# Reordering the ScalarE and VectorE step bodies of the software-pipelined conv block

A Trainium2 kernel in raw Bass, reviewed for correctness before it was run.

## The reference

~~~python
import numpy as np
import jax
import jax.numpy as jnp
def _softmax(x, axis=-1):
    return jax.nn.softmax(x, axis=axis)
def _gelu(x):
    return jax.nn.gelu(x, approximate=True)
def _silu(x):
    return jax.nn.silu(x)
def _sigmoid(x):
    return jax.nn.sigmoid(x)
def _layernorm(x, axis=-1, eps=1e-5):
    m = jnp.mean(x, axis=axis, keepdims=True)
    v = jnp.var(x, axis=axis, keepdims=True)
    return (x - m) / jnp.sqrt(v + eps)
def _scatter_add(tgt, idx, src, axis=0):
    return tgt.at[idx].add(src)
def _segment_sum(src, seg, n):
    return jax.ops.segment_sum(src, seg, n)
kernel_name = 'mk_conv_seq_d1_conv_nchw128_a1e073'
def setup_inputs(seed: int = 0):
    np.random.seed(seed)
    _w = jnp.asarray
    def _rec_inputs():
        import jax
        import jax.numpy as jnp
        _gk = jax.random.key(seed)
        x = -0.000125 + 0.9999 * jax.random.normal(jax.random.fold_in(_gk, 1), (4, 128, 128, 512), jnp.float32)
        return x
    x = _rec_inputs()
    def _L0_conv_setup():
        import jax, jax.numpy as jnp
        import numpy as np
        EPS = 1e-06
        KH, KW = (3, 3)
        def _rmsnorm2d(x, g):
            ms = jnp.mean(jnp.square(x), axis=1, keepdims=True)
            return x * jax.lax.rsqrt(ms + EPS) * g[None, :, None, None]
        key = jax.random.key(seed)
        ks = jax.random.split(key, 5)
        B, C, F, T = (4, 128, 128, 512)
        H = 2 * C
        x = jax.random.normal(ks[0], (B, C, F, T), dtype=jnp.float32)
        g_norm = jnp.ones((C,), dtype=jnp.float32)
        w_in = jax.random.normal(ks[1], (2 * H, C), dtype=jnp.float32) * 0.05
        b_in = jnp.zeros((2 * H,), dtype=jnp.float32)
        w_dw = jax.random.normal(ks[2], (H, 1, KH, KW), dtype=jnp.float32) * 0.1
        b_dw = jnp.zeros((H,), dtype=jnp.float32)
        w_out = jax.random.normal(ks[3], (C, H), dtype=jnp.float32) * 0.05
        b_out = jnp.zeros((C,), dtype=jnp.float32)
        return {'x': x, 'g_norm': g_norm, 'w_in': w_in, 'b_in': b_in, 'w_dw': w_dw, 'b_dw': b_dw, 'w_out': w_out, 'b_out': b_out}
    _L0_conv_all = _L0_conv_setup()
    _L0_conv_in = {k: v for k, v in _L0_conv_all.items() if k in ('g_norm', 'w_in', 'b_in', 'w_dw', 'b_dw', 'w_out', 'b_out', )}
    del _L0_conv_all
    return {
        "x": x,
        "L0_conv_g_norm": _L0_conv_in["g_norm"],
        "L0_conv_w_in": _L0_conv_in["w_in"],
        "L0_conv_b_in": _L0_conv_in["b_in"],
        "L0_conv_w_dw": _L0_conv_in["w_dw"],
        "L0_conv_b_dw": _L0_conv_in["b_dw"],
        "L0_conv_w_out": _L0_conv_in["w_out"],
        "L0_conv_b_out": _L0_conv_in["b_out"],
    }
def reference(x, L0_conv_g_norm, L0_conv_w_in, L0_conv_b_in, L0_conv_w_dw, L0_conv_b_dw, L0_conv_w_out, L0_conv_b_out):
    import jax
    import jax.numpy as jnp
    def _L0_conv_ref(x, g_norm, w_in, b_in, w_dw, b_dw, w_out, b_out):
        import jax, jax.numpy as jnp
        import numpy as np
        EPS = 1e-06
        KH, KW = (3, 3)
        def _rmsnorm2d(x, g):
            ms = jnp.mean(jnp.square(x), axis=1, keepdims=True)
            return x * jax.lax.rsqrt(ms + EPS) * g[None, :, None, None]
        B, C, F, T = x.shape
        H = w_dw.shape[0]
        y = _rmsnorm2d(x, g_norm)
        ab = jnp.einsum('oc,bcft->boft', w_in, y) + b_in[None, :, None, None]
        a, b = (ab[:, :H], ab[:, H:])
        y = a * jax.nn.sigmoid(b)
        y = jax.lax.conv_general_dilated(y, w_dw, window_strides=(1, 1), padding=[((KH - 1) // 2, KH // 2), (KW - 1, 0)], dimension_numbers=('NCHW', 'OIHW', 'NCHW'), feature_group_count=H) + b_dw[None, :, None, None]
        y = jax.nn.silu(y)
        out = jnp.einsum('co,boft->bcft', w_out, y) + b_out[None, :, None, None]
        return x + out
    def _gn(v, G=32, eps=1e-5):
        B_, C_, H_, W_ = v.shape
        g = v.reshape(B_, G, C_ // G, H_, W_)
        m = jnp.mean(g, axis=(2, 3, 4), keepdims=True)
        s = jnp.var(g, axis=(2, 3, 4), keepdims=True)
        return ((g - m) / jnp.sqrt(s + eps)).reshape(v.shape)
    def _ln_c(v, eps=1e-6):
        m = jnp.mean(v, axis=1, keepdims=True)
        s = jnp.var(v, axis=1, keepdims=True)
        return (v - m) / jnp.sqrt(s + eps)
    def _ln_t(v, eps=1e-5):
        m = jnp.mean(v, axis=-1, keepdims=True)
        s = jnp.var(v, axis=-1, keepdims=True)
        return (v - m) / jnp.sqrt(s + eps)
    def _to_tokens(v):
        B_, C_, H_, W_ = v.shape
        return v.reshape(B_, C_, H_ * W_).transpose(0, 2, 1)
    def _from_tokens(t, like):
        B_, C_, H_, W_ = like.shape
        return t.transpose(0, 2, 1).reshape(B_, C_, H_, W_)
    x = _L0_conv_ref(x, L0_conv_g_norm, L0_conv_w_in, L0_conv_b_in, L0_conv_w_dw, L0_conv_b_dw, L0_conv_w_out, L0_conv_b_out)
    return x
_drawn_inputs = setup_inputs
def setup_inputs(seed=0):
    import zlib
    import numpy as np
    out = dict(_drawn_inputs(seed))
    spreads = {'L0_conv_g_norm': (1.0, 0.6),
     'L0_conv_b_in': (0.0, 0.8),
     'L0_conv_b_dw': (0.0, 0.1),
     'L0_conv_b_out': (0.0, 0.1)}
    factors = {}
    for name, (base, spread) in spreads.items():
        noise = np.random.default_rng([zlib.crc32(name.encode()), seed]).standard_normal(out[name].shape)
        drawn = base * np.exp(spread * noise) if base else spread * noise
        out[name] = jnp.asarray(drawn.astype(out[name].dtype))
    for name, factor in factors.items():
        out[name] = (out[name] * factor).astype(out[name].dtype)
    return out
~~~

## The kernel before

This version passed the check below.

~~~python
import concourse.bass as bass
from concourse import mybir
from contextlib import ExitStack
EPS = 1e-6
KH, KW = 3, 3
ROWS = 2
STEPS = 8
YRING = 4
MID = [(1, kw) for kw in range(KW)]
SIDE = [(kh, kw) for kh in (0, 2) for kw in range(KW)]
OWN = (0, 1)
FIRST = MID[0]
PE_TAPS = [tap for tap in SIDE if tap != OWN]
TAPS = [MID + [OWN], MID[1:] + SIDE]
class Step:
    def __init__(self, image, group, k, pairs, images):
        self.image, self.group, self.k, self.pairs, self.images = image, group, k, pairs, images
        self.static = isinstance(image, int) and isinstance(group, int)
    def pair(self, lag):
        return Pair(self, self.k - lag)
class Pair:
    def __init__(self, step, off):
        self.step, self.off = step, off
        self.slot = off % STEPS
        if step.static:
            at = step.image * step.pairs + step.group * STEPS + off
            self.exists = 0 <= at < step.images * step.pairs
        else:
            self.exists = True
    def count(self, per_pair, more):
        s = self.step
        return (s.image * s.pairs + s.group * STEPS) * per_pair + (self.off * per_pair + more)
    def follows(self, n):
        s = self.step
        if s.static:
            return s.image * s.pairs + s.group * STEPS + self.off >= n
        assert STEPS + self.off >= n
        return True
    def laps(self, more):
        s = self.step
        return (s.image * (s.pairs // STEPS) + s.group) * 16 + (self.off // STEPS + more) * 16
    def laps2(self, more):
        s = self.step
        return (s.image * s.pairs + s.group * STEPS) * 8 + (self.off // 2 + more) * 16
    def first_of_image(self):
        return isinstance(self.step.group, int) and (self.step.group * STEPS + self.off) % self.step.pairs == 0
    def last_of_image(self):
        return isinstance(self.step.group, int) and (self.step.group * STEPS + self.off + 1) % self.step.pairs == 0
    def next_exists(self):
        return Pair(self.step, self.off + 1).exists
    def tap_rows(self, kh):
        return [r for r in range(ROWS)
                if not (kh == 0 and r == 0 and self.first_of_image())
                and not (kh == 2 and r == ROWS - 1 and self.last_of_image())]
    def place(self):
        s = self.step
        at = s.group * STEPS + self.off
        if isinstance(s.group, int) and s.group * STEPS + self.off < 0:
            return s.image - 1, at + s.pairs
        if s.static and at >= s.pairs:
            return s.image + at // s.pairs, at % s.pairs
        return s.image, at
def run_steps(engine, images, pairs, body):
    groups = pairs // STEPS
    def group(image, g):
        for k in range(STEPS):
            body(Step(image, g, k, pairs, images))
    group(0, 0)
    with engine.Fori(1, groups) as g:
        group(0, g)
    with engine.Fori(1, images) as image:
        group(image, 0)
        with engine.Fori(1, groups) as g:
            group(image, g)
    group(images, 0)
def conv_block(nc, x, g_norm, w_in_t, b_in, w_dw, b_dw, w_out_t, b_out, out):
    fp32, f32r = mybir.dt.float32, mybir.dt.float32r
    ALU, ACT = mybir.AluOpType, mybir.ActivationFunctionType
    B, C, F, T = x.shape
    HB = w_dw.shape[1]
    PAIRS = F // ROWS
    PT = ROWS * T
    TPP = PT // 128
    TP = T + KW + 1
    PAD = KW - 1
    x_v = x.rearrange("b c f t -> b c (f t)")
    out_v = out.rearrange("b c f t -> b c (f t)")
    rinv_dram = nc.dram_tensor("rinv_dram", [2, PT], fp32).ap()
    ctx = ExitStack()
    with ctx:
        def sb(name, shape, dt=fp32):
            return ctx.enter_context(nc.sbuf_tensor(name, shape, dt))
        def ps(name, shape):
            return ctx.enter_context(nc.psum_tensor(name, shape, fp32))
        def sem(name):
            return ctx.enter_context(nc.semaphore(name))
        ident = sb("ident", [128, 128])
        ones = sb("ones", [128, 2])
        neg_half = sb("neg_half", [128, TPP])
        g_sb = sb("g_sb", [128, 1])
        win = sb("win", [128, 2 * HB * 128])
        win_hi = sb("win_hi", [128, 2 * HB * 128], f32r)
        win_lo = sb("win_lo", [128, 2 * HB * 128], f32r)
        wout = sb("wout", [128, HB, 128])
        wdw = sb("wdw", [128, HB, KH * KW])
        diag = sb("diag", [128, 128])
        diag_hi = sb("diag_hi", [128, len(PE_TAPS), 128], f32r)
        diag_lo = sb("diag_lo", [128, len(PE_TAPS), 128], f32r)
        bin_sb = sb("bin_sb", [128, 2 * HB])
        bin_half = sb("bin_half", [128, 2 * HB])
        half = sb("half", [128, 1])
        bdw_sb = sb("bdw_sb", [128, HB])
        bout_sb = sb("bout_sb", [128, 1])
        xr = sb("xr", [128, STEPS, PT])
        xsq = sb("xsq", [128, 2, PT])
        ms_sb = sb("ms_sb", [128, 2, TPP])
        rinv = sb("rinv", [128, 2, TPP])
        rinv_b = sb("rinv_b", [128, 2, PT])
        xn = sb("xn", [128, 2, T])
        xn_hi = sb("xn_hi", [128, 2, T], f32r)
        xn_lo = sb("xn_lo", [128, 2, T], f32r)
        sig = sb("sig", [128, 2, HB, T])
        ab = sb("ab", [128, 2, HB, T])
        y = sb("y", [128, HB, YRING * ROWS, TP])
        y_hi = sb("y_hi", [128, YRING * ROWS, TP], f32r)
        y_lo = sb("y_lo", [128, YRING * ROWS, TP], f32r)
        u = sb("u", [128, 2, ROWS, T])
        z = sb("z", [128, HB, 2, PT])
        o = sb("o", [128, 2, T])
        p_norm = ps("p_norm", [128, T])
        p_b = ps("p_b", [128, T])
        p_a = ps("p_a", [128, T])
        p_o = ps("p_o", [128, T])
        p_conv = [ps(f"p_conv{i}", [128, ROWS, T]) for i in range(2)]
        weights_loaded = sem("weights_loaded")
        ident_zero, ident_ready = sem("ident_zero"), sem("ident_ready")
        setup = sem("setup")
        weights_ready = sem("weights_ready")
        x_loaded = [sem(f"x_loaded{i}") for i in range(STEPS)]
        stored = [sem(f"stored{i}") for i in range(STEPS)]
        sq_ready, ms_ready, ms_read = sem("sq_ready"), sem("ms_ready"), sem("ms_read")
        rinv_ready = sem("rinv_ready")
        rinv_out = [sem(f"rinv_out{i}") for i in range(2)]
        rinv_in = [sem(f"rinv_in{i}") for i in range(2)]
        xn_ready = [sem("xn0_ready"), sem("xn1_ready")]
        xn_hi_ready, xn_lo_ready = sem("xn_hi_ready"), sem("xn_lo_ready")
        b_ready, a_ready = sem("b_ready"), sem("a_ready")
        tanh_ready, sig_ready, ab_ready = sem("tanh_ready"), sem("sig_ready"), sem("ab_ready")
        y_ready, y_hi_ready, y_lo_ready = sem("y_ready"), sem("y_hi_ready"), sem("y_lo_ready")
        conv_ready = sem("conv_ready")
        first_done = sem("first_done")
        tap_done = [sem(f"tap{h}_done") for h in range(HB)]
        z_ready = [sem(f"z{h}_ready") for h in range(HB)]
        p_o_ready, o_ready, out_ready = sem("p_o_ready"), sem("o_ready"), sem("out_ready")
        LOADS = 7
        block = ctx.enter_context(nc.Block())
        @block.sync
        def _(sp):
            for dst, src in ((win[:, :], w_in_t), (g_sb[:, :], g_norm), (bin_sb[:, :], b_in),
                             (wdw[:, :, :], w_dw), (bdw_sb[:, :], b_dw), (wout[:, :, :], w_out_t),
                             (bout_sb[:, :], b_out)):
                sp.dma_start(dst, src).then_inc(weights_loaded, 16)
            def body(s):
                q, p = s.pair(STEPS), s.pair(0)
                if q.exists:
                    image, at = q.place()
                    sp.wait_ge(out_ready, q.count(2, 2))
                    sp.dma_start(out_v[bass.ds(image, 1), :, bass.ds(at * PT, PT)].rearrange("o c n -> c (o n)"),
                                 xr[:, q.slot, :]).then_inc(stored[q.slot], 16)
                if p.exists:
                    image, at = p.place()
                    if p.follows(STEPS):
                        sp.wait_ge(stored[p.slot], p.laps(0))
                    sp.dma_start(xr[:, p.slot, :],
                                 x_v[bass.ds(image, 1), :, bass.ds(at * PT, PT)].rearrange("o c n -> c (o n)")
                                 ).then_inc(x_loaded[p.slot], 16)
                p = s.pair(1)
                if p.exists:
                    i = p.slot % 2
                    sp.wait_ge(rinv_ready, p.count(1, 1))
                    sp.dma_start(rinv_dram[i, :].rearrange("(p j) -> p j", j=TPP), rinv[:, i, :]
                                 ).then_inc(rinv_out[i], 16)
                    sp.wait_ge(rinv_out[i], p.laps2(1))
                    sp.dma_start(rinv_b[:, i, :], rinv_dram[i:i + 1, :].to_broadcast([128, PT])
                                 ).then_inc(rinv_in[i], 16)
            run_steps(sp, B, PAIRS, body)
            for i in range(STEPS):
                sp.wait_ge(stored[i], 16 * B * PAIRS // STEPS)
        @block.gpsimd
        def _(pool):
            nc.gpsimd.memset(ident[:, :], 0.0).then_inc(ident_zero, 1)
            pool.wait_ge(ident_zero, 1)
            nc.gpsimd.affine_select(out=ident[:, :], in_=ident[:, :], compare_op=ALU.not_equal, fill=1.0,
                                    base=0, pattern=[[-1, 128]], channel_multiplier=1).then_inc(ident_ready, 1)
            nc.gpsimd.memset(neg_half[:, :], -0.5).then_inc(ident_ready, 1)
            pool.wait_ge(ident_ready, 2)
            def inverse_rms(p):
                if not p.exists:
                    return
                pool.wait_ge(ms_read, p.count(1, 1))
                if p.follows(2):
                    pool.wait_ge(xn_ready[0], p.count(1, -1))
                nc.gpsimd.tensor_tensor(rinv[:, p.slot % 2, :], ms_sb[:, p.slot % 2, :], neg_half[:, :],
                                        ALU.pow).then_inc(rinv_ready, 1)
            def y_low(p, r):
                if not p.exists:
                    return
                pool.wait_ge(y_hi_ready, p.count(2, r + 1))
                a = (p.slot % YRING) * ROWS + r
                nc.gpsimd.tensor_tensor(y_lo[:, a, PAD:PAD + T], y[:, 0, a, PAD:PAD + T],
                                        y_hi[:, a, PAD:PAD + T].bitcast(fp32), ALU.subtract
                                        ).then_inc(y_lo_ready, 1)
            def normalise(p, r):
                if not p.exists:
                    return
                pool.wait_ge(rinv_in[p.slot % 2], p.laps2(1))
                if p.follows(1):
                    pool.wait_ge(xn_lo_ready, p.count(2, r - 1))
                nc.gpsimd.tensor_tensor(xn[:, r, :], xr[:, p.slot, r * T:(r + 1) * T],
                                        rinv_b[:, p.slot % 2, r * T:(r + 1) * T],
                                        ALU.mult).then_inc(xn_ready[r], 1)
            def xn_low(p, r):
                if not p.exists:
                    return
                pool.wait_ge(xn_hi_ready, p.count(2, r + 1))
                nc.gpsimd.tensor_tensor(xn_lo[:, r, :], xn[:, r, :], xn_hi[:, r, :].bitcast(fp32),
                                        ALU.subtract).then_inc(xn_lo_ready, 1)
            def gate(p, r):
                if not p.exists:
                    return
                pool.wait_ge(sig_ready, p.count(2, r + 1))
                pool.wait_ge(ab_ready, p.count(4, 2 * r + 2))
                if p.follows(YRING):
                    pool.wait_ge(tap_done[0], p.count(len(TAPS[0]), (1 - YRING) * len(TAPS[0])))
                    pool.wait_ge(tap_done[1], p.count(len(TAPS[1]), (2 - YRING) * len(TAPS[1])))
                nc.gpsimd.tensor_tensor(y[:, :, (p.slot % YRING) * ROWS + r, PAD:PAD + T],
                                        sig[:, r, :, :], ab[:, r, :, :], ALU.mult).then_inc(y_ready, 1)
            def add_x(p, r):
                if not p.exists:
                    return
                pool.wait_ge(o_ready, p.count(2, r + 1))
                xs = xr[:, p.slot, r * T:(r + 1) * T]
                nc.gpsimd.tensor_tensor(xs, o[:, r, :], xs, ALU.add).then_inc(out_ready, 1)
            def body(s):
                xn_low(s.pair(2), 1)
                add_x(s.pair(7), 1)
                normalise(s.pair(1), 1)
                y_low(s.pair(3), 1)
                gate(s.pair(2), 0)
                add_x(s.pair(6), 0)
                inverse_rms(s.pair(0))
                xn_low(s.pair(1), 0)
                y_low(s.pair(2), 0)
                gate(s.pair(2), 1)
            run_steps(pool, B, PAIRS, body)
        @block.scalar
        def _(act):
            act.wait_ge(weights_ready, 1)
            def square(p):
                if not p.exists:
                    return
                act.wait_ge(x_loaded[p.slot], p.laps(1))
                if p.follows(2):
                    act.wait_ge(ms_ready, p.count(1, -1))
                nc.scalar.activation(xsq[:, p.slot % 2, :], xr[:, p.slot, :], ACT.Square).then_inc(sq_ready, 1)
            def xn_high(p, r):
                if not p.exists:
                    return
                act.wait_ge(xn_ready[r], p.count(1, 1))
                if p.follows(1):
                    act.wait_ge(a_ready, p.count(4, 2 * r - 2))
                nc.scalar.activation(xn_hi[:, r, :], xn[:, r, :], ACT.Copy).then_inc(xn_hi_ready, 1)
            def gate_inputs(p, r, h):
                if not p.exists:
                    return
                if p.follows(1):
                    act.wait_ge(y_ready, p.count(2, r - 1))
                act.wait_ge(b_ready, p.count(4, 2 * r + h + 1))
                nc.scalar.activation(sig[:, r, h, :], p_b[:, :], ACT.Tanh, bias=bin_half[:, HB + h:HB + h + 1],
                                     scale=0.5).then_inc(tanh_ready, 1)
                act.wait_ge(a_ready, p.count(4, 2 * r + h + 1))
                nc.scalar.activation(ab[:, r, h, :], p_a[:, :], ACT.Identity, bias=bin_sb[:, h:h + 1]
                                     ).then_inc(ab_ready, 1)
            def sigmoid(p, r):
                if not p.exists:
                    return
                act.wait_ge(tanh_ready, p.count(4, 2 * r + 2))
                nc.scalar.activation(sig[:, r, :, :], sig[:, r, :, :], ACT.Identity, bias=half[:, 0:1],
                                     scale=0.5).then_inc(sig_ready, 1)
            def y_high(p, r):
                if not p.exists:
                    return
                act.wait_ge(y_ready, p.count(2, r + 1))
                if p.follows(YRING):
                    act.wait_ge(conv_ready, p.count(2, 2 * (2 - YRING)))
                a = (p.slot % YRING) * ROWS + r
                nc.scalar.activation(y_hi[:, a, PAD:PAD + T], y[:, 0, a, PAD:PAD + T], ACT.Copy
                                     ).then_inc(y_hi_ready, 1)
            def silu(p, h):
                if not p.exists:
                    return
                act.wait_ge(tap_done[h], p.count(len(TAPS[h]), len(TAPS[h])))
                if p.follows(2):
                    act.wait_ge(p_o_ready, p.count(2, -2))
                conv = (p_conv[p.slot % 2] if h == 0 else u[:, p.slot % 2])[:, :, :].rearrange("p r t -> p (r t)")
                nc.scalar.activation(z[:, h, p.slot % 2, :], conv, ACT.Silu, bias=bdw_sb[:, h:h + 1]
                                     ).then_inc(z_ready[h], 1)
            def first_tap(p):
                if not p.exists:
                    return
                act.wait_ge(y_ready, p.count(2, 2))
                if p.follows(2):
                    act.wait_ge(z_ready[1], p.count(1, -1))
                a, (kh, kw) = (p.slot % YRING) * ROWS, FIRST
                nc.scalar.activation(u[:, p.slot % 2, :, :], y[:, 1, a:a + ROWS, kw:kw + T], ACT.Copy,
                                     scale=wdw[:, 1, kh * KW + kw:kh * KW + kw + 1]).then_inc(first_done, 1)
            def projected(p, r):
                if not p.exists:
                    return
                act.wait_ge(p_o_ready, p.count(2, r + 1))
                if p.follows(1):
                    act.wait_ge(out_ready, p.count(2, r - 1))
                nc.scalar.activation(o[:, r, :], p_o[:, :], ACT.Identity, bias=bout_sb[:, 0:1]
                                     ).then_inc(o_ready, 1)
            def body(s):
                gate_inputs(s.pair(2), 0, 0)
                y_high(s.pair(3), 1)
                square(s.pair(0))
                gate_inputs(s.pair(2), 0, 1)
                sigmoid(s.pair(2), 0)
                silu(s.pair(5), 1)
                projected(s.pair(6), 0)
                xn_high(s.pair(1), 0)
                gate_inputs(s.pair(2), 1, 0)
                silu(s.pair(5), 0)
                y_high(s.pair(2), 0)
                gate_inputs(s.pair(2), 1, 1)
                sigmoid(s.pair(2), 1)
                projected(s.pair(6), 1)
                xn_high(s.pair(1), 1)
                first_tap(s.pair(3))
            run_steps(act, B, PAIRS, body)
        @block.vector
        def _(dve):
            n = [0]
            def link(ins):
                n[0] += 1
                ins.then_inc(setup, 1)
                dve.wait_ge(setup, n[0])
            def split(hi, lo, src):
                link(nc.vector.tensor_copy(hi, src))
                link(nc.vector.tensor_tensor(lo, src, hi.bitcast(fp32), ALU.subtract))
            nc.vector.memset(ones[:, :], 1.0)
            nc.vector.memset(y[:, :, :, 0:PAD], 0.0)
            nc.vector.memset(y_hi[:, :, 0:PAD].bitcast(fp32), 0.0)
            link(nc.vector.memset(y_lo[:, :, 0:PAD].bitcast(fp32), 0.0))
            dve.wait_ge(weights_loaded, 16 * LOADS)
            dve.wait_ge(ident_ready, 2)
            link(nc.vector.tensor_scalar(bin_half[:, :], bin_sb[:, :], 0.5, None, ALU.mult))
            link(nc.vector.tensor_scalar(win[:, :], win[:, :], g_sb[:, 0:1], None, ALU.mult))
            split(win_hi[:, :], win_lo[:, :], win[:, :])
            nc.vector.memset(half[:, :], 0.5)
            for i, (kh, kw) in enumerate(PE_TAPS):
                tap = kh * KW + kw
                link(nc.vector.tensor_scalar(diag[:, :], ident[:, :], wdw[:, 0, tap:tap + 1], None, ALU.mult))
                split(diag_hi[:, i, :], diag_lo[:, i, :], diag[:, :])
            nc.vector.memset(diag[:, 0:1], 0.0).then_inc(weights_ready, 1)
            def mean_squares(p):
                if not p.exists:
                    return
                dve.wait_ge(ms_ready, p.count(1, 1))
                if p.follows(2):
                    dve.wait_ge(rinv_ready, p.count(1, -1))
                nc.vector.tensor_scalar(ms_sb[:, p.slot % 2, :], p_norm[:, 0:TPP], 1.0 / C, EPS,
                                        ALU.mult, ALU.add).then_inc(ms_read, 1)
            def normalise(p, r):
                if not p.exists:
                    return
                dve.wait_ge(rinv_in[p.slot % 2], p.laps2(1))
                if p.follows(1):
                    dve.wait_ge(xn_lo_ready, p.count(2, r - 1))
                nc.vector.tensor_tensor(xn[:, r, :], xr[:, p.slot, r * T:(r + 1) * T],
                                        rinv_b[:, p.slot % 2, r * T:(r + 1) * T],
                                        ALU.mult).then_inc(xn_ready[r], 1)
            def tap(p, h, i):
                if not p.exists:
                    return
                kh, kw = TAPS[h][i]
                if i > 0:
                    dve.wait_ge(tap_done[h], p.count(len(TAPS[h]), i))
                elif h == 0:
                    dve.wait_ge(conv_ready, p.count(2, 2))
                else:
                    dve.wait_ge(first_done, p.count(1, 1))
                if h == 1 and (kh, kw) == (2, 0) and p.next_exists():
                    dve.wait_ge(y_ready, p.count(2, 3))
                rows = p.tap_rows(kh)
                at = [((p.slot % YRING) * ROWS + r + kh - 1) % (YRING * ROWS) for r in rows]
                runs = [(rows[0], at[0], len(rows))]
                if len(rows) == 2 and at[1] != at[0] + 1:
                    runs = [(rows[0], at[0], 1), (rows[1], at[1], 1)]
                w = wdw[:, h, kh * KW + kw:kh * KW + kw + 1]
                for r, a, k in runs:
                    acc = (p_conv[p.slot % 2] if h == 0 else u[:, p.slot % 2])[:, r:r + k, :]
                    src = y[:, h, a:a + k, kw:kw + T]
                    last = nc.vector.scalar_tensor_tensor(out=acc, in0=src, scalar=w, in1=acc,
                                                          op0=ALU.mult, op1=ALU.add)
                last.then_inc(tap_done[h], 1)
            def body(s):
                tap(s.pair(4), 1, 0)
                tap(s.pair(5), 0, 0)
                tap(s.pair(4), 1, 1)
                tap(s.pair(5), 0, 1)
                tap(s.pair(4), 1, 2)
                tap(s.pair(5), 0, 2)
                tap(s.pair(4), 1, 3)
                tap(s.pair(5), 0, 3)
                tap(s.pair(4), 1, 4)
                normalise(s.pair(1), 0)
                tap(s.pair(4), 1, 5)
                mean_squares(s.pair(0))
                tap(s.pair(4), 1, 6)
                tap(s.pair(4), 1, 7)
            run_steps(dve, B, PAIRS, body)
        @block.tensor
        def _(pe):
            pe.wait_ge(weights_ready, 1)
            def three_pass(psum, parts, first=True, last=True):
                todo = [m for w_hi, w_lo, v_hi, v_lo in parts for m in ((w_lo, v_hi), (w_hi, v_hi), (w_hi, v_lo))]
                for i, (w, v) in enumerate(todo):
                    ins = nc.tensor.matmul(psum, w, v, start=first and i == 0, stop=last and i == len(todo) - 1)
                return ins
            def sum_squares(p):
                if not p.exists:
                    return
                pe.wait_ge(sq_ready, p.count(1, 1))
                if p.follows(1):
                    pe.wait_ge(ms_read, p.count(1, 0))
                tokens = xsq[:, p.slot % 2, :].rearrange("c (p j) -> c j p", j=TPP)
                for j in range(TPP):
                    last = nc.tensor.matmul(p_norm[:, j:j + 1], tokens[:, j, :], ones[:, 0:1],
                                            start=True, stop=True)
                last.then_inc(ms_ready, 1)
            def project_in(p, r, h):
                if not p.exists:
                    return
                pe.wait_ge(xn_hi_ready, p.count(2, r + 1))
                pe.wait_ge(xn_lo_ready, p.count(2, r + 1))
                if p.follows(1) or r or h:
                    pe.wait_ge(tanh_ready, p.count(4, 2 * r + h))
                cols = slice((HB + h) * 128, (HB + h + 1) * 128)
                three_pass(p_b[:, :], [(win_hi[:, cols], win_lo[:, cols], xn_hi[:, r, :], xn_lo[:, r, :])]
                           ).then_inc(b_ready, 1)
                if p.follows(1) or r or h:
                    pe.wait_ge(ab_ready, p.count(4, 2 * r + h))
                cols = slice(h * 128, (h + 1) * 128)
                three_pass(p_a[:, :], [(win_hi[:, cols], win_lo[:, cols], xn_hi[:, r, :], xn_lo[:, r, :])]
                           ).then_inc(a_ready, 1)
            def conv(p, r):
                if not p.exists:
                    return
                rows = r + 2 if p.next_exists() else 2
                pe.wait_ge(y_hi_ready, p.count(2, rows))
                pe.wait_ge(y_lo_ready, p.count(2, rows))
                if p.follows(2):
                    pe.wait_ge(z_ready[0], p.count(1, -1))
                taps = [(kh, kw) for kh, kw in PE_TAPS if r in p.tap_rows(kh)]
                for kh, kw in taps:
                    i = PE_TAPS.index((kh, kw))
                    at = ((p.slot % YRING) * ROWS + r + kh - 1) % (YRING * ROWS)
                    last = three_pass(p_conv[p.slot % 2][:, r, :],
                                      [(diag_hi[:, i, :], diag_lo[:, i, :],
                                        y_hi[:, at, kw:kw + T], y_lo[:, at, kw:kw + T])],
                                      (kh, kw) == taps[0], (kh, kw) == taps[-1])
                last.then_inc(conv_ready, 1)
            def project_out(p, r):
                if not p.exists:
                    return
                for h in range(HB):
                    pe.wait_ge(z_ready[h], p.count(1, 1))
                if p.follows(1) or r:
                    pe.wait_ge(o_ready, p.count(2, r))
                cols = slice(r * T, (r + 1) * T)
                for h in range(HB):
                    last = nc.tensor.matmul(p_o[:, :], wout[:, h, :], z[:, h, p.slot % 2, cols],
                                            start=(h == 0), stop=(h == HB - 1))
                last.then_inc(p_o_ready, 1)
            def body(s):
                project_in(s.pair(2), 0, 0)
                project_out(s.pair(6), 0)
                project_in(s.pair(2), 0, 1)
                sum_squares(s.pair(0))
                conv(s.pair(4), 0)
                project_in(s.pair(2), 1, 0)
                project_out(s.pair(6), 1)
                project_in(s.pair(2), 1, 1)
                conv(s.pair(4), 1)
            run_steps(pe, B, PAIRS, body)
def kernel(x, L0_conv_g_norm, L0_conv_w_in, L0_conv_b_in, L0_conv_w_dw, L0_conv_b_dw, L0_conv_w_out, L0_conv_b_out):
    import numpy as np
    import concourse.bacc as bacc
    from concourse.bass_utils import run_bass_kernel_spmd
    x = np.ascontiguousarray(x)
    C = x.shape[1]
    H = L0_conv_w_dw.shape[0]
    HB = H // 128
    arrays = {
        "x": x,
        "g_norm": np.ascontiguousarray(L0_conv_g_norm).reshape(C, 1),
        "w_in_t": np.ascontiguousarray(np.asarray(L0_conv_w_in).T),
        "b_in": np.ascontiguousarray(np.asarray(L0_conv_b_in).reshape(2 * HB, 128).T),
        "w_dw": np.ascontiguousarray(np.asarray(L0_conv_w_dw).reshape(HB, 128, KH * KW).transpose(1, 0, 2)),
        "b_dw": np.ascontiguousarray(np.asarray(L0_conv_b_dw).reshape(HB, 128).T),
        "w_out_t": np.ascontiguousarray(np.asarray(L0_conv_w_out).T.reshape(HB, 128, C).transpose(1, 0, 2)),
        "b_out": np.ascontiguousarray(L0_conv_b_out).reshape(C, 1),
    }
    nc = bacc.Bacc("TRN2", target_bir_lowering=False, num_devices=1)
    args = [nc.dram_tensor(name, a.shape, mybir.dt.from_np(a.dtype), kind="ExternalInput").ap()
            for name, a in arrays.items()]
    out = nc.dram_tensor("out", x.shape, mybir.dt.float32, kind="ExternalOutput").ap()
    conv_block(nc, *args, out)
    r = run_bass_kernel_spmd(nc, [arrays], core_ids=[0])
    return r.results[0]["out"]
~~~

## The change

The change rebalances the hand-scheduled step of the fused RMS-norm, gated projection and depthwise-conv kernel. On ScalarE the SiLU of the first channel half moves behind the second row's gate inputs and sigmoid, so GpSimd gets its gate operands sooner. On VectorE the normalise and mean-square steps move forward, and the taps of the two halves are interleaved differently, so the next pair's norm chain starts earlier. Semaphores, buffers and arithmetic are unchanged.

~~~diff
--- before.py
+++ after.py
@@ -331,12 +331,12 @@
                 silu(s.pair(5), 1)
                 projected(s.pair(6), 0)
                 xn_high(s.pair(1), 0)
                 gate_inputs(s.pair(2), 1, 0)
-                silu(s.pair(5), 0)
                 y_high(s.pair(2), 0)
                 gate_inputs(s.pair(2), 1, 1)
                 sigmoid(s.pair(2), 1)
+                silu(s.pair(5), 0)
                 projected(s.pair(6), 1)
                 xn_high(s.pair(1), 1)
                 first_tap(s.pair(3))
             run_steps(act, B, PAIRS, body)
@@ -406,20 +406,20 @@
                     last = nc.vector.scalar_tensor_tensor(out=acc, in0=src, scalar=w, in1=acc,
                                                           op0=ALU.mult, op1=ALU.add)
                 last.then_inc(tap_done[h], 1)
             def body(s):
+                tap(s.pair(5), 0, 0)
                 tap(s.pair(4), 1, 0)
-                tap(s.pair(5), 0, 0)
+                normalise(s.pair(1), 0)
                 tap(s.pair(4), 1, 1)
                 tap(s.pair(5), 0, 1)
                 tap(s.pair(4), 1, 2)
+                mean_squares(s.pair(0))
+                tap(s.pair(4), 1, 3)
                 tap(s.pair(5), 0, 2)
-                tap(s.pair(4), 1, 3)
+                tap(s.pair(4), 1, 4)
                 tap(s.pair(5), 0, 3)
-                tap(s.pair(4), 1, 4)
-                normalise(s.pair(1), 0)
                 tap(s.pair(4), 1, 5)
-                mean_squares(s.pair(0))
                 tap(s.pair(4), 1, 6)
                 tap(s.pair(4), 1, 7)
             run_steps(dve, B, PAIRS, body)
         @block.tensor
~~~

## The check

The check is the build for the chip, then a run in the instruction-level simulator with its race detector on. The run must end, and the outputs must be finite and agree with the reference within bounds. The ways it can end:

A. it passes
B. a data race: two accesses to the same memory (SBUF, PSUM or DRAM) that nothing orders, a PSUM bank conflict among them
C. a semaphore race: a wait that different increments can meet, or an increment or clear that is not ordered with a wait and can change what the wait sees
D. deadlock or hang: instructions wait on each other for ever, whether the build finds the cycle, the simulator stops, or the run times out
E. NaN or inf turns up in an output or on the way
F. wrong values: finite, but they differ from the reference by more than the check allows
G. a read of memory that was never written or still holds another tile's data, or an access out of bounds
H. the build refuses the kernel: no space, an operand or instruction that the hardware rules do not allow, or a check of the builder such as low-precision accumulation
I. the chip stops the program with an error

## The review, before the run

Notation: step n works on pair n-lag, and each engine runs its own list in order. Only the ScalarE and VectorE orders changed. Every ordering that was carried by program order, rather than by an explicit wait, must therefore be checked again.

**Ring `y` (4 pairs of 2 rows), least trusted.**
- GpSimd `gate(p, r)` writes `y[:, :, (p.slot % YRING) * ROWS + r, ...]` for both halves. It overwrites row r of pair p-4.
- VectorE reads the h=0 half in `tap(p, 0, i)`, whose list is `MID + [OWN]` with `OWN = (0, 1)`. With kh=0, row 0 of pair q reads row 1 of pair q-1. So row 1 of pair p-4 is last read by `tap(p-3, 0, 3)`.
- The guard is `tap_done[0]` at `p.count(len(TAPS[0]), (1 - YRING) * len(TAPS[0]))`, which is 4p-12 = 4(p-3). That covers pairs 0..p-4 and not pair p-3. The h=1 guard uses `(2 - YRING)` and does cover p-3.
- First case, n=6: `gate(4, 1)` writes ring row 1 and waits for `tap_done[0] >= 4`. `tap(1, 0, 3)` reads ring rows 1 and 2 at columns 1..512 and raises the count to 8. The write covers columns 2..513, so the two overlap.

What ordered them before:
- `silu(s.pair(5), 0)` waits for all four taps of pair n-5. It stood ahead of `sigmoid(s.pair(2), 1)`, whose `sig_ready` `gate(n-2, 1)` awaits.
- `mean_squares` and `normalise` also followed `tap(s.pair(5), 0, 3)` on VectorE, and they feed GpSimd through `ms_read` and ScalarE through `xn_ready[0]`.

After the change:
- The SiLU comes after the sigmoid.
- `normalise` is 3rd and `mean_squares` 7th on VectorE, while `tap(5,0,3)` is 11th.
- Other waits for the final `tap_done[0]` of pair n-5 come too late: `gate(n-1, *)` belongs to the next step.
- `tap_done[1]` in this gate needs 8(n-4), which finishes in VectorE step n-1.
- `ab_ready` reaches PE `project_in(n-2,1,1)` and earlier PE work, none of which needs a VectorE entry past the 7th.

So the read by `tap(n-5,0,3)` and the write by `gate(n-2,1)` have no order. The engines are independent, as the Trainium skill's architecture page states; only semaphores order them. By rough timing the tap probably ends before the gate starts, so values may still come out right, but a race detector does not need an actual overlap.

`gate(n-2, 0)` is safe: row 0 of pair n-6 is last read on the h=0 side by that pair's own taps, inside the 4(n-5) guard.

**Other buffers, found safe.**
- `p_conv`: `conv(p)` waits for `z_ready[0] >= p-1`, so SiLU of p-2 is done. Taps of n-5 and conv of n-4 use different bank pairs.
- `z`: SiLU waits for `p_o_ready >= 2p-2`, so both projections of p-2 are done.
- `u`: `first_tap` waits for `z_ready[1]`, and each tap waits for its predecessor's count.
- `xn`: `normalise(p, 0)` waits for `xn_lo_ready >= 2p-1`, the row-0 subtract of p-1, itself after `xn_high`.
- `ms_sb`, `p_norm`, `rinv_b`: guarded by `rinv_ready`, `ms_read` and `xn_ready[0]`, independent of the move.
- `y_hi`: `conv_ready >= 2(p-2)` covers pairs up to p-3, as needed.

**Deadlock.**
- `tap(5,0,0)`, now first, needs the last PE entry of step n-1.
- `tap(4,1,0)` needs `first_tap` from ScalarE step n-1.
- `normalise` needs SP's round trip, which starts from GpSimd step n-1.
- `mean_squares` needs `square` and `sum_squares` of step n, neither waiting on later VectorE work.
- `silu(5,0)` needs the 11th VectorE entry, which does not need a later ScalarE entry of the same step. No cycle appears.

**Semaphores.** Each semaphore keeps one incrementing engine and its per-pair count. The order of increments within `tap_done[0]`, `tap_done[1]`, `z_ready[h]` and `xn_ready[0]` is unchanged.

**Shapes, initialisation, numerics.** Operands, padding memsets and the order of accumulation within each half are the same as in the passing version.

Chances: A 9%, B 84%, C 1%, D 2%, E 0.5%, F 2%, G 0.5%, H 0.5%, I 0.5%.

Forecast: B

## The result

The version failed with a data race.

~~~text
RaceCondition: Single-core race (core 0)
WRITE(y) without proper synchronization with prior op READ(y) which is DVE instruction #67, but this WRITE is only synchronized with DVE instructions through #63.
Prior Instruction I-4429 : DVE TensorScalarPtr wait:S[tap0_done]>=7 out=[dt.float32@p_conv1_set:[[1024, 128], [1, 1024]]] in=[dt.float32@y_set+517:[[8256, 128], [516, 2], [1, 512]], dt.float32@wdw_set+1:[[18, 128], [1, 1]], dt.float32@p_conv1_set:[[1024, 128], [1, 1024]]] op0=AluOpType.mult reverse0=False op1=AluOpType.add reverse1=False apply_transpose=False is_tensor_scalar_addr=False is_scalar_tensor_tensor=True is_tensor_tensor_scan=False negate_second_output=False  update:S[tap0_done]++1
Current Instruction I-868 :  PL TensorTensor wait:S[tap1_done]>=16 out=[dt.float32@y_set+518:[[8256, 128], [4128, 2], [1, 512]]] in=[dt.float32@sig_set+1024:[[2048, 128], [1, 1024]], dt.float32@ab_set+1024:[[2048, 128], [1, 1024]]] op=AluOpType.mult  update:S[y_ready]++1
~~~

## The repair

A later version passed the same check. Against the failing version:

~~~diff
--- before.py
+++ after.py
@@ -8,7 +8,7 @@
 YRING = 4
 MID = [(1, kw) for kw in range(KW)]
 SIDE = [(kh, kw) for kh in (0, 2) for kw in range(KW)]
-OWN = (0, 1)
+OWN = (2, 0)
 FIRST = MID[0]
 PE_TAPS = [tap for tap in SIDE if tap != OWN]
 TAPS = [MID + [OWN], MID[1:] + SIDE]
~~~

## Why

**The fault.** `gate(p, r)` on GpSimd overwrites a row of the four-pair ring `y`, and its guard for the h=0 half does not cover the last reader of row 1. The guard is `pool.wait_ge(tap_done[0], p.count(len(TAPS[0]), (1 - YRING) * len(TAPS[0])))`, which is 4p-12 and covers pairs up to p-4. With `OWN = (0, 1)`, the fourth h=0 tap has kh=0, so its row 0 reads row 1 of the pair before. Row 1 of pair p-4 is therefore still read by `tap(p-3, 0, 3)`.

This guard was equally short in the version that passed. There the order of the step bodies closed the gap in two ways.
- On VectorE, `normalise(s.pair(1), 0)` and `mean_squares(s.pair(0))` came after `tap(s.pair(5), 0, 3)`. Before `gate(s.pair(2), 1)`, GpSimd runs `inverse_rms`, which waits on `ms_read`, and `xn_low(s.pair(1), 0)`, which waits on `xn_hi_ready` and through `xn_high` on `xn_ready[0]`.
- On ScalarE, `silu(s.pair(5), 0)` waited for all four taps before `sigmoid(s.pair(2), 1)`, whose `sig_ready` the gate needs.

The change moved `normalise` and `mean_squares` ahead of that tap and the SiLU behind the sigmoid, so the covers on both engines went.

**The message, decoded.**
- The write starts at `y_set+518` = 516 + 2, which is ring row 1 after the padding. It waits for `tap1_done` at 16 = 8p-16, so it is `gate(4, 1)` in step 6. Its h=0 wait, on `tap0_done`, is only 4.
- The read starts at `y_set+517` = 516 + 1, which is ring rows 1 and 2 with kw=1. It waits for `tap0_done` at 7 = 4·1+3, so it is `tap(1, 0, 3)`, also in step 6.
- VectorE data instructions, counted from 1, are 25 in setup, then 1, 2, 2, 2, 10 and 14 in steps 0 to 5, making 56. In step 6, `tap(1, 0, 3)` is the 11th, so #67. `mean_squares(6)` is the 7th, so #63.

The phrase "only synchronized with DVE instructions through #63" is thus the `ms_read` link through `inverse_rms`. Four entries later stands the tap that nothing orders.

**The repair.** Its one changed line is `OWN = (2, 0)`. `PE_TAPS` and `TAPS` follow from it, so (0, 1) moves to TensorE and (2, 0) to VectorE. TensorE reads `y_hi` and `y_lo`, never `y`. The h=0 taps of pair q now read pair q and row 0 of pair q+1, never pair q-1. The last h=0 reader of pair p-4 is pair p-4 itself, which the 4p-12 guard covers.

The new forward read is ordered too. `tap(p, 0, 0)` waits for `conv_ready` at 2p+2, `conv(p, 1)` waits for `y_hi_ready` at 2p+3, and `y_high` waits for `y_ready`. The special wait for `(2, 0)` under `h == 1` is not needed for h=0. `y_hi` still allows for a kh=0 reader through `(2 - YRING)`.

This cures the fault, and the new step orders stay as they are. Raising the guard to `(2 - YRING)` is another candidate, not run.

**Not settled.** The message shows missing order. It does not show that the write overtook the read, or that any value was wrong. By the code, the VectorE reordering alone would have left the ScalarE cover in place; not run.

## On a chip

Yes, potentially: the Trainium skill's architecture overview says the engines run in parallel and synchronise only through semaphores, so a late VectorE tap could read pair p's gated row in place of row 1 of pair p-4 and put finite wrong values into the h=0 convolution. By the code nothing prevents it, but how often the timing would allow it is not shown.

## The review in hindsight

The review was right, and it named the buffer, the pair of instructions and the first step. The deciding move was to compare the guard's 4p-12 with the row that `OWN = (0, 1)` reaches back to. It then asked which program-order links had covered the gap and found all of them moved. It placed `mean_squares` 7th on VectorE and found that the PE work behind `ab_ready` needs no "VectorE entry past the 7th"; the 7th entry is the tool's #63, and its 11th entry is #67.

One sentence is weaker than the rest: "By rough timing the tap probably ends before the gate starts". No durations were worked out, and no run shows it. The forecast did not depend on it. The review could also have said outright that the VectorE move alone would have left the ScalarE cover in place.

## What to carry to other kernels

When the order of instructions within an engine's list changes, look for buffer guards that were short all along and were held up by a wait elsewhere in program order. For each reused row, find its last reader on each engine, including reads from neighbouring rows by a stencil, and check that the writer's own wait covers that reader's count. Two candidates to check are raising the count the writer waits for, which must not close a cycle of waits, and moving the offending read to an operand that has its own guard, as the repair did.
